# A change to a kernel

A Trainium2 kernel in raw Bass. Each change is traced through the code before it is run; then its result is given, and at the end why.

## The inputs

The reference program's inputs, by name, type and shape:

~~~text
L0_attn_x: float32 [8, 256, 256]
L0_attn_Wqkv: float32 [256, 768]
L0_attn_bqkv: float32 [768]
L0_attn_Wout: float32 [256, 256]
L0_attn_bout: float32 [256]
L0_attn_slopes: float32 [16]
L0_ffn_gate_w: float32 [64, 256]
L0_ffn_w_gate: float32 [64, 96, 256]
L0_ffn_w_up: float32 [64, 96, 256]
L0_ffn_w_down: float32 [64, 256, 96]
L1_attn_slope_rate: float32 [16, 1, 1]
L1_attn_w_qkv: float32 [6144, 256]
L1_attn_w_gate: float32 [2048, 256]
L1_attn_w_out: float32 [256, 2048]
L1_attn_norm_w: float32 [2048]
L1_ffn_w_gate: float32 [1024, 256]
L1_ffn_w_up: float32 [1024, 256]
L1_ffn_w_down: float32 [256, 1024]
~~~

## The kernel

This version passes the check below. Parts that the changes do not touch are left out, as marked.

~~~python
from contextlib import ExitStack
import numpy as np
import concourse.bass as bass
from concourse import mybir
F32 = mybir.dt.float32
F32R = mybir.dt.float32r
BF16 = mybir.dt.bfloat16
I32 = mybir.dt.int32
U32 = mybir.dt.uint32
ALU = mybir.AluOpType
ACT = mybir.ActivationFunctionType
AX = mybir.AxisListType.X
P = 128
NB, SEQ, D = 8, 256, 256
T = NB * SEQ
TB = SEQ // P
DC = D // P
# ... lines 18 to 20 left out
E, TOPK, FE = 64, 8, 96
CAP = 2 * T * TOPK // E
CT = CAP // P
H1, HD1 = 16, 128
C1 = H1 * HD1
FH = 1024
# ... lines 27 to 33 stand in the diff
W1_PIECES = E // 2
# ... lines 35 to 41 stand in the diff
NCONST = _at
def shape_constants():
    p = np.arange(P)[:, None]
    i = np.arange(SEQ)[None, :]
# ... lines 46 to 52 stand in the diff
    put("ones", 1.0)
    put("parity", np.concatenate([(p // HD0) % 2 == 0, (p // HD0) % 2 == 1], 1))
    put("slot0", np.arange(E)[None, :] * CAP + 1.0)
    return c
class Steps:
    def __init__(self, eng, sem, per, turn):
        self.eng, self.sem, self.per, self.base, self.n = eng, sem, per, turn * per, 0
# ... lines 60 to 62 left out
    def settled(self, alone=None):
        self.eng.wait_ge(self.sem, self.base + self.n)
        if alone is not None:
            self.eng.sem_inc(alone, 1)
# ... lines 67 to 73 stand in the diff
            return ctx.enter_context(nc.sbuf_tensor(name, shape, dt))
        def sem(name):
# ... lines 76 to 82 stand in the diff
        D1 = sb("D1", [P, H1, SEQ])
        W1 = sb("W1", [P, W1_WORDS])
        nrm = sb("nrm", [P, H1])
        SLOT = sb("SLOT", [P, NB, TB * TOPK], I32)
        WGT = sb("WGT", [P, NB, TB * TOPK])
        ones_b = sb("ones_b", [P, P], BF16)
        before_b = sb("before_b", [P, P], BF16)
        sel_b = sb("sel_b", [P, TB, E], BF16)
        seen_b = sb("seen_b", [P, TB, E], BF16)
        bn = sb("bn", [P, TB, 6])
        bn2 = sb("bn2", [P, TB, 6])
        mv = sb("mv", [P, TB, 2])
        mv2 = sb("mv2", [P, TB, 2])
        var = sb("var", [P, TB])
# ... lines 97 to 108 stand in the diff
                n = int(np.prod(shape))
                v = tensor[:, at[0]:at[0] + n]
                at[0] += n
                assert at[0] <= tensor.shape[1], at[0]
                if dt != tensor.dtype:
                    v = v.bitcast(dt)
                if len(shape) > 1:
                    names = "abcd"[:len(shape)]
                    v = v.rearrange(f"p ({' '.join(names)}) -> p {' '.join(names)}",
                                    **{n: s for n, s in zip(names, shape)})
                return v
            return take
        def stage(*tensors):
            with ExitStack() as own:
                takes = [region(own.enter_context(nc.sbuf_tensor(name, [P, words], dt)))
# ... lines 124 to 139 stand in the diff
        GW = take([DC, E])
        bqk = take([4])
# ... lines 142 to 168 left out
        take, take_r = stage(("experts", EXPERT_WORDS, F32), ("experts_r", EXPERT_R_WORDS, F32R))
        WE = DC * 2 * FE
        Wraw = [take([WE + D]) for _ in range(2)]
        Whi, Wlo = ([take_r([WE + D], F32R) for _ in range(2)] for _ in range(2))
        all_ids = take([E, CT], I32)
        idx = [take([CT], I32) for _ in range(2)]
        xg = [take([CT, D]) for _ in range(2)]
        xhi, xlo = ([take_r([DC, CAP], F32R) for _ in range(2)] for _ in range(2))
# ... lines 177 to 204 stand in the diff
        a_sel_steps a_ntop a_exp a_selb a_rank_ps a_pos_steps a_slot_steps a_scat a_tok a_ids a_stored a_x1sum
# ... lines 206 to 212 stand in the diff
        S = {n: sem(n) for n in NAMES}
        b_wgu = [sem(f"b_wgu{i}") for i in range(2)]
        b_wdn = [sem(f"b_wdn{i}") for i in range(2)]
# ... lines 216 to 221 stand in the diff
        NSMALL = 6
        B2 = 2
        FIRST_IDS = 4
        LASTB = NB - 1
        block = ctx.enter_context(nc.Block())
# ... lines 227 to 233 stand in the diff
            sp.dma_start(nrm[:], norm1).then_inc(S["norm_loaded"], 16)
            sp.wait_ge(S["small_loaded"], 16 * NSMALL)
            sp.dma_start(X[:, TB:, :], x[:, TB:, :]).then_inc(S["x_loaded"], 16)
            sp.wait_ge(S["no_id_ready"], 1)
            n = no_id.shape[1]
            tab = slot_ids.rearrange("(a p n) o -> a p (n o)", a=E * CAP // (P * n), p=P)
            for a in range(tab.shape[0]):
                sp.dma_start(tab[a], no_id.bitcast(I32)).then_inc(S["table_filled"], 16)
            def store_xhat(b):
                sp.wait_ge(S["a_xh2"], b + 1)
                sp.dma_start(xhat_rows[bass.ds(b * SEQ, SEQ), :].rearrange("(t p) d -> p t d", p=P),
                             xh2).then_inc(S["a_stored"], 16)
# ... lines 246 to 251 stand in the diff
                    "(e p c) o -> p e (c o)", p=P, c=CT)).then_inc(S[loaded], 16)
            def load_expert(e, s):
                after(sp, "b_wlo", e - 1)
                after(sp, "b_dlo", e - 1)
                sp.dma_start(Wraw[s][:, 0:WE], moe_in[bass.ds(e, 1)].rearrange("a p n -> (a p) n")
                             ).then_inc(b_wgu[s], 16)
                sp.dma_start(Wraw[s][0:FE, WE:], moe_down[bass.ds(e, 1)].rearrange("a f d -> (a f) d")
                             ).then_inc(b_wdn[s], 16)
            def store_expert(e, s):
                sp.wait_ge(S["b_ya"], e + 1)
                sp.wait_ge(S["b_yb"], e + 1)
# ... lines 263 to 270 left out
            sp.wait_ge(S["a_ids"], 16 * NB * TB * TOPK)
# ... lines 272 to 274 left out
            def load_layer1(i):
                n = W1_WORDS // W1_PIECES
                sp.dma_start(W1[:, bass.ds(i * n, n)], w1[:, bass.ds(i * n, n)]).then_inc(S["l1_loaded"], 16)
# ... lines 278 to 287 left out
            for s in range(2):
                sp.wait_ge(b_stored[s], 16 * E // 2)
# ... lines 290 to 296 stand in the diff
            pool.wait_ge(S["a_scat"], b + 1)
            pool.tensor_copy(tok, tokens[:, bass.ds(b * TB, TB)]).then_inc(S["a_tok"], 1)
            pool.wait_ge(S["a_tok"], b + 1)
            pool.sem_inc(S["pool_carrier"], 1)
            for c in range(TB * TOPK):
                pool.indirect_dma_start(
                    slot_ids, bass.IndirectOffsetOnAxis(ap=scat[:, c:c + 1].bitcast(U32), axis=0),
                    tok[:, c // TOPK:c // TOPK + 1], None, bounds_check=E * CAP - 1, oob_is_err=False,
                ).then_inc(S["a_ids"], 16)
        def rsqrt(pool, ready, done, v, r, n):
            pool.wait_ge(S[ready], n)
# ... lines 308 to 313 stand in the diff
            rsqrt(pool, "a_var", "a_rstd", var[:], rstd[:], 1)
            pool.memset(qz, 0.0).then_inc(S["cleared"], 1)
            def turn(b, ahead, back, scatter):
                if back:
# ... lines 318 to 325 left out
            pool.wait_ge(S["small_loaded"], 16 * NSMALL)
            pool.wait_ge(S["table_filled"], 16 * (E * CAP // (P * no_id.shape[1])))
# ... lines 328 to 335 left out
            pool.wait_ge(S["a_stored"], 16 * NB)
            pool.wait_ge(S["a_slot_steps"], NB * SLOT_STEPS)
            def gather(e, s):
                if not isinstance(e, int) or e >= B2:
                    pool.wait_ge(S["b_x_ps"], e - 1)
                    pool.wait_ge(b_rows[s], (e - s) * 32)
                    pool.sem_inc(S["pool_carrier"], 1)
# ... lines 343 to 345 left out
                pool.sem_inc(S["pool_carrier"], 1)
                for c in range(CT):
                    pool.indirect_dma_start(
                        xg[s][:, c, :], None, xhat_rows,
                        bass.IndirectOffsetOnAxis(ap=idx[s][:, c:c + 1].bitcast(U32), axis=0),
                        bounds_check=T - 1, oob_is_err=False).then_inc(b_rows[s], 16)
            pool.wait_ge(S["b_first_ids"], 16)
            pool.wait_ge(S["xg_cleared"], 1)
# ... lines 354 to 362 left out
            def slots_of(b):
                pool.tensor_copy(sidx, SLOT[:, b, :] if isinstance(b, int) else
                                 SLOT[:, bass.ds(b, 1), :].rearrange("p a n -> p (a n)")
# ... lines 366 to 379 stand in the diff
                    rsqrt(pool, "d_var", "d_rms", var2[:], rstd2[:], b)
                    rsqrt(pool, "d_var4", "d_rstd4", var2[:], rstd2[:], b)
                if ahead:
                    pool.wait_ge(S["d_comb_steps"], (b + 1) * COMB_STEPS)
                    slots_of(b + 1)
                for h in range(H1):
                    if ahead and h < TOPK:
# ... lines 387 to 394 stand in the diff
                        pool.wait_ge(S["d_sq"], b * H1 + h + 1)
                        if h > 1:
                            pool.wait_ge(S["d_ssq"], b * (H1 - 1) + h - 1)
                        pool.tensor_tensor(ssq, ssq, sq[h % 2], ALU.add).then_inc(S["d_ssq"], 1)
            dturn(0, True, False)
            with pool.Fori(1, LASTB) as b:
                dturn(b, True, True)
            dturn(LASTB, False, True)
            rsqrt(pool, "d_var", "d_rms", var2[:], rstd2[:], NB)
            rsqrt(pool, "d_var4", "d_rstd4", var2[:], rstd2[:], NB)
        @block.tensor
        def _(pe):
            def transpose4(dst, src):
# ... lines 408 to 414 stand in the diff
                after(pe, "a_pos_steps", (b - 2) * POS_STEPS)
                transpose4(bank[0], xhA).then_inc(S["a_xT_ps"], 1)
            def a_query(b):
                pe.wait_ge(S["a_xT"], b + 1)
                if isinstance(b, int) and b == 0:
                    pe.wait_ge(S["w0_loaded"], 16)
# ... lines 421 to 439 left out
            def a_out(b):
                pe.wait_ge(S["a_oT"], b + 1)
                after(pe, "a_q", NG * (b + 2 if not isinstance(b, int) or b < LASTB else NB))
                if isinstance(b, int) and b == 0:
                    pe.wait_ge(S["w0o_loaded"], 32)
# ... lines 445 to 464 left out
            def a_attend(b, g):
# ... lines 466 to 472 left out
                for hh in range(G0):
                    h = g * G0 + hh
                    col = (hh % 2) * SEQ
                    last = g % 2 == 1 and hh == G0 - 1
# ... lines 477 to 501 left out
            def turn(b, front, ahead, back):
# ... lines 503 to 520 left out
                if back:
                    a_logits(b - 1)
                if front:
# ... lines 524 to 527 left out
                if back:
# ... lines 529 to 535 stand in the diff
            a_value(0)
# ... lines 537 to 539 left out
            turn(0, True, True, False)
            turn(1, True, True, True)
            with pe.Fori(2, LASTB) as b:
                turn(b, True, True, True)
            turn(LASTB, True, False, True)
            turn(NB, False, False, True)
            pe.wait_ge(S["a_pos_steps"], NB * POS_STEPS)
            def b_trans(e, s):
                pe.wait_ge(b_rows[s], (e - s) * 32 + 64)
# ... lines 549 to 555 stand in the diff
                pe.wait_ge(S["b_xlo"], 2 * e + 2)
                after(pe, "b_h", e - 1)
                for w in range(2):
                    n = 0
                    for c in range(DC):
                        at = (c * 2 + w) * FE
                        for W, x_ in ((Whi, xhi), (Whi, xlo), (Wlo, xhi)):
                            ins = pe.matmul(bank[2 + 2 * s + w][0:FE, :], W[s][:, at:at + FE], x_[s][:, c, :],
# ... lines 564 to 587 left out
            with pe.Fori(1, E // B2 - 1) as i:
# ... lines 589 to 594 left out
            pe.wait_ge(S["w1o_scaled"], 1)
# ... lines 596 to 606 stand in the diff
                for n in range(8):
# ... lines 608 to 632 stand in the diff
                qk = qkD[h % 2]
# ... lines 634 to 636 left out
            def d_attend(b, h):
                pe.wait_ge(S["d_p"], b * H1 + h + 1)
                pe.wait_ge(S["d_g"], b * H1 + h + 1)
                Ph = PD[h % 2]
# ... lines 641 to 645 left out
            def d_project_out(b, h):
# ... lines 647 to 653 left out
                ins.then_inc(S["d_y_ps"], 1)
# ... lines 655 to 679 stand in the diff
                        if t == 0:
                            pe.wait_ge(S["d_h"], b * HJ + j + 1)
                        ins = pe.matmul(bank[5][:, t * D:(t + 1) * D], hF[:, j, t * P:(t + 1) * P],
                                        WFd[:, j, :], start=(j == 0), stop=(j == HJ - 1))
                ins.then_inc(S["d_dn_ps"], 1)
            def dturn(b, front, back):
                if front:
                    d_trans3(b)
                    d_values(b)
                if back:
                    d_trans4(b - 1)
                    d_ffn(b - 1)
                if front:
                    if back:
                        after(pe, "d_out", b)
                    d_project(b, 0)
                    for h in range(H1):
                        d_scores(b, h)
                        if h + 1 < H1:
                            d_project(b, h + 1)
                        d_attend(b, h)
                        if h:
                            d_project_out(b, h - 1)
                    d_project_out(b, H1 - 1)
                    d_square_sums(b)
# ... lines 705 to 710 left out
        def _(act):
            act.dma_start(slope[:, 0:H0], slopes0.partition_broadcast(P)).then_inc(S["small_loaded"], 16)
            act.dma_start(slope[:, H0:], slopes1.partition_broadcast(P)).then_inc(S["small_loaded"], 16)
            act.dma_start(bqk, b0qk).then_inc(S["small_loaded"], 16)
            act.dma_start(bv, b0v.partition_broadcast(P)).then_inc(S["small_loaded"], 16)
            act.dma_start(bo, b0out.partition_broadcast(P)).then_inc(S["small_loaded"], 16)
            act.dma_start(tokens[:], ids).then_inc(S["small_loaded"], 16)
            act.wait_ge(S["consts_loaded"], 16)
            act.wait_ge(S["nslope_ready"], 1)
# ... lines 720 to 726 left out
            def copy(dst, src, ready, n, done):
                act.wait_ge(S[ready], n)
                nc.scalar.activation(dst, src, ACT.Copy).then_inc(S[done], 1)
            def split(a, n=DC):
                return a.rearrange("p (a b) -> p a b", a=n)
# ... lines 732 to 766 left out
            def turn(b, front, ahead, back):
# ... lines 768 to 792 left out
            act.wait_ge(S["a_slot_steps"], NB * SLOT_STEPS)
            act.wait_ge(S["a_stored"], 16 * NB)
            act.wait_ge(S["a_ids"], 16 * NB * TB * TOPK)
            def b_copy(e, s):
                after(act, "b_gu_ps", 2 * e - 2)
                act.wait_ge(S["b_x_ps"], e + 1)
                for c in range(DC):
                    nc.scalar.activation(xhi[s][:, c, :], bank[c][:, :], ACT.Copy).then_inc(S["b_xhi"], 1)
            def b_gate_up(e, s):
                act.wait_ge(b_wgu[s], (e - s) * 8 + 16)
                after(act, "b_gu_ps", 2 * e - 2)
                nc.scalar.activation(Whi[s][:, 0:WE], Wraw[s][:, 0:WE], ACT.Copy).then_inc(S["b_whi"], 1)
            def b_down(e, s):
                act.wait_ge(b_wdn[s], (e - s) * 8 + 16)
                after(act, "b_y_ps", 2 * e - 2)
                nc.scalar.activation(Whi[s][0:FE, WE:], Wraw[s][0:FE, WE:], ACT.Copy).then_inc(S["b_dhi"], 1)
# ... lines 809 to 836 left out
            with act.Fori(1, E // B2 - 1) as i:
# ... lines 838 to 841 left out
            b_result(E - 1, 1)
# ... lines 843 to 865 stand in the diff
                                     ACT.Silu).then_inc(S["d_qk"], 1)
# ... lines 867 to 872 stand in the diff
                elif h > 1:
# ... lines 874 to 877 left out
                nc.scalar.activation(ssq if h == 0 else sq[h % 2], bank[5 + h % 2][:, SEQ:2 * SEQ],
# ... lines 879 to 897 stand in the diff
            nc.vector.memset(vz, 0.0).then_inc(S["cleared_v"], 1)
            nc.vector.memset(seen_b[:], 0.0)
            def decay(dst, ready, done):
                for g in range(4):
                    hs = slice(4 * g, 4 * g + 4)
                    dve.wait_ge(S[ready], g + 1)
                    ins = nc.vector.tensor_tensor(dst[:, hs, :], dst[:, hs, :],
                                                  causal.unsqueeze(1).broadcast_to([P, 4, SEQ]), ALU.mult)
                ins.then_inc(S[done], 1)
            def variances(src, bn_, mv_, var_, steps_sem, per, turn, var_done):
                st = Steps(dve, S[steps_sem], per, turn)
# ... lines 909 to 916 left out
            def scale_rows(src, dst, mv_, rstd_, turn, rstd_done, free, done):
                for name, n in free:
                    after(dve, name, n)
                dve.wait_ge(S[rstd_done], turn + 1)
# ... lines 921 to 924 left out
            def normalize(src, dst, bn_, mv_, var_, rstd_, steps_sem, per, turn, var_done, rstd_done, free, done):
                variances(src, bn_, mv_, var_, steps_sem, per, turn, var_done)
# ... lines 927 to 934 left out
            def a_vals(b, m):
# ... lines 936 to 938 left out
                for t in range(TB):
                    dst = vz[:, t, m * n:(m + 1) * n, :].rearrange("p a b -> p (a b)")
                    dst = bass.AP(dst.tensor, dst.offset, [dst.ap[0], [P + HD0, n], [1, HD0]])
# ... lines 942 to 970 left out
            def a_select(b):
# ... lines 972 to 976 left out
                dve.sem_inc(S["dve_carrier"], 1)
# ... lines 978 to 1042 left out
            def turn(b, stats, front, ahead, back, back2):
# ... lines 1044 to 1072 left out
            dve.wait_ge(S["x_first"], 16)
            a_stats(0)
            a_norm(0)
            dve.wait_ge(S["small_loaded"], 16 * NSMALL)
            nc.vector.tensor_scalar(nslope[:], slope[:], -1.0, None, ALU.mult).then_inc(S["nslope_ready"], 1)
            dve.wait_ge(S["consts_loaded"], 16)
# ... lines 1079 to 1082 left out
            nc.vector.tensor_copy(ones_b[:], ones).then_inc(S["bf_ready"], 1)
            nc.vector.tensor_copy(before_b[:], const("before")).then_inc(S["bf_ready"], 1)
# ... lines 1085 to 1087 left out
            dve.wait_ge(S["x_loaded"], 16)
# ... lines 1089 to 1100 left out
            dve.wait_ge(S["a_ids"], 16 * NB * TB * TOPK)
            dve.wait_ge(S["a_stored"], 16 * NB)
            def b_copy(e, s):
                after(dve, "b_gu_ps", 2 * e - 2)
                for c in range(DC):
                    dve.wait_ge(S["b_xhi"], 2 * e + c + 1)
                    nc.vector.tensor_tensor(xlo[s][:, c, :], bank[c][:, :], xhi[s][:, c, :].bitcast(F32),
                                            ALU.subtract).then_inc(S["b_xlo"], 1)
            def b_gate_up(e, s):
                dve.wait_ge(S["b_whi"], e + 1)
                after(dve, "b_gu_ps", 2 * e - 2)
                nc.vector.tensor_tensor(Wlo[s][:, 0:WE], Wraw[s][:, 0:WE], Whi[s][:, 0:WE].bitcast(F32),
                                        ALU.subtract).then_inc(S["b_wlo"], 1)
            def b_down(e, s):
                dve.wait_ge(S["b_dhi"], e + 1)
                after(dve, "b_y_ps", 2 * e - 2)
                nc.vector.tensor_tensor(Wlo[s][0:FE, WE:], Wraw[s][0:FE, WE:], Whi[s][0:FE, WE:].bitcast(F32),
                                        ALU.subtract).then_inc(S["b_dlo"], 1)
# ... lines 1119 to 1123 left out
            def b_rest(e, s):
                dve.wait_ge(S["b_hhi"], e + 1)
                after(dve, "b_y_ps", 2 * e - 2)
                nc.vector.tensor_tensor(hlo[s][0:FE, :], hB[s][0:FE, :], hhi[s][0:FE, :].bitcast(F32),
                                        ALU.subtract).then_inc(S["b_hlo"], 1)
# ... lines 1129 to 1145 left out
            ins.then_inc(S["xg_cleared"], 1)
# ... lines 1147 to 1154 left out
            with dve.Fori(1, E // B2 - 1) as i:
# ... lines 1156 to 1158 left out
            b_result(E - 2, 0)
            b_result(E - 1, 1)
# ... lines 1161 to 1167 stand in the diff
            ins.then_inc(S["w1o_scaled"], 1)
            def d_combine(b, k):
                for t in range(TB):
                    c = t * TOPK + k
                    dve.wait_ge(d_row[c], b * 16 + 16)
                if k:
                    dve.wait_ge(S["d_comb_steps"], b * COMB_STEPS + TB * k)
# ... lines 1175 to 1181 stand in the diff
                after(dve, "d_comb_steps", b * COMB_STEPS)
                nc.vector.tensor_scalar(wcur[:], WGT[:, b, :] if isinstance(b, int) else
                                        WGT[:, bass.ds(b, 1), :].rearrange("p a n -> p (a n)"),
                                        1.0, None, ALU.mult).then_inc(S["d_wcur"], 1)
                dve.wait_ge(S["d_wcur"], b + 1)
            def d_norm3(b):
                dve.wait_ge(S["d_comb_steps"], (b + 1) * COMB_STEPS)
# ... lines 1189 to 1192 left out
            def d_mask(b, h):
# ... lines 1194 to 1196 left out
                nc.vector.tensor_tensor(PD[h % 2][:, 0:2, :].rearrange("p a b -> p (a b)"), s[:, 0:SEQ],
                                        D1[:, h, :], ALU.mult)
                nc.vector.tensor_tensor(PD[h % 2][:, 2, :], s[:, SEQ:SEQ + P], D1[:, h, 0:P],
                                        ALU.mult).then_inc(S["d_p"], 1)
            def d_gate(b, h):
                dve.wait_ge(S["d_sq"], b * H1 + h + 1)
                after(dve, "d_y_ps", b * H1 + h - 1)
# ... lines 1204 to 1214 stand in the diff
                                                         op0=ALU.mult, op1=ALU.add)
                ins.then_inc(S["d_x3"], 1)
# ... lines 1217 to 1238 stand in the diff
                            d_weights(b + 1)
                        if ahead and 2 <= h < 2 + TOPK:
                            d_combine(b + 1, h - 2)
# ... lines 1242 to 1247 stand in the diff
            d_norm3(0)
            dturn(0, True, True, False)
            dturn(1, True, True, True)
            with dve.Fori(2, LASTB) as b:
                dturn(b, True, True, True)
            dturn(LASTB, False, True, True)
            dturn(NB, False, False, True)
# ... lines 1255 to 1257 left out
COMB_STEPS = TB * TOPK
def _chunks(a):
    return np.ascontiguousarray(a.reshape(-1, P, a.shape[1]).transpose(1, 0, 2))
def kernel(**inputs):
    import concourse.bacc as _bacc
# ... lines 1263 to 1270 stand in the diff
    ins = {
        "x": a["L0_attn_x"].reshape(T // P, P, D).transpose(1, 0, 2),
        "consts": shape_constants(),
        "ids": np.arange(T, dtype=np.int32).reshape(T // P, P).T,
        "w0": _chunks(a["L0_attn_Wqkv"]),
        "b0qk": bqkv[:2 * D].reshape(4, P).T,
        "b0v": bqkv[2 * D:],
        "w0out": _chunks(a["L0_attn_Wout"]),
        "b0out": a["L0_attn_bout"],
        "slopes0": a["L0_attn_slopes"],
        "gatew": _chunks(a["L0_ffn_gate_w"].T),
        "moe_in": gu,
# ... lines 1283 to 1292 stand in the diff
    for name, v in ins.items():
        v = np.ascontiguousarray(v)
        arrays[f"in_{name}"] = v
        args.append(nc.dram_tensor(f"in_{name}", v.shape, mybir.dt.from_np(v.dtype), kind="ExternalInput").ap())
    args.append(nc.dram_tensor("out_0", (T, D), F32, kind="ExternalOutput").ap())
    args.append(nc.dram_tensor("xhat_rows", (T, D), F32, kind="Internal").ap())
    args.append(nc.dram_tensor("slot_ids", (E * CAP, 1), I32, kind="Internal").ap())
    args.append(nc.dram_tensor("y_rows", (E * CAP, D), F32, kind="Internal").ap())
# ... lines 1301 to 1303 left out
~~~

## The check

Each version is built for the chip and then run in the instruction-level simulator with its race detector on. The run must end, and the outputs must be finite and agree with the reference within bounds. A version can fail by a data race, a semaphore race, a deadlock, NaN or inf, wrong values, a read of memory that it has not written, or a refusal by the build. The simulator fills memory that was never written with NaN and refuses most reads of bytes that still belong to an earlier tile.

## Change 1, to the kernel above

~~~diff
--- before.py
+++ after.py
@@ -27,7 +27,11 @@
 HJ = FH // P
 EPS_LN, EPS_RMS = 1e-5, 1e-6
 LOWEST = -3.0e38
-STAGE_WORDS = 16500
+VG = C1 // 512
+RING = 4
+STAGE_WORDS = 16900
+LAYER1_WORDS = 11400
+LAYER1_R_WORDS = 4 * DC * 512 + 4 * DC * SEQ
 EXPERT_WORDS = 2 * (DC * 2 * FE + D) + (E + 2) * CT + 4 * CT * D + 2 * CAP
 EXPERT_R_WORDS = 4 * (DC * 2 * FE + D) + 4 * DC * CAP + 4 * CAP
 W1_WORDS = DC * C1 * 4 + H1 * D + 3 * HJ * D
@@ -35,7 +39,7 @@
 DROPPED = 65536.0
 CONSTS = {}
 _at = 0
-for _name, _n in (("ident", P), ("dist", SEQ), ("causal", SEQ), ("before", P), ("ones", P),
+for _name, _n in (("dist", SEQ), ("causal", SEQ), ("before", P), ("ones", P),
                   ("parity", 2), ("slot0", E)):
     CONSTS[_name] = (_at, _at + _n)
     _at += _n
@@ -46,7 +50,6 @@
     c = np.zeros((P, NCONST), np.float32)
     def put(name, a):
         c[:, CONSTS[name][0]:CONSTS[name][1]] = a
-    put("ident", p == np.arange(P)[None, :])
     put("dist", np.maximum(i - p, 0))
     put("causal", i >= p)
     put("before", p < np.arange(P)[None, :])
@@ -67,7 +70,7 @@
     def end(self):
         assert self.n == self.per, (self.n, self.per)
 def build(nc, x, consts, ids, w0, b0qk, b0v, w0out, b0out, slopes0, gatew, moe_in, moe_down,
-          slopes1, w1, norm1, out,
+          slopes1, w1, norm1, identity, out,
           xhat_rows, slot_ids, y_rows):
     with ExitStack() as ctx:
         def sb(name, shape, dt=F32):
@@ -76,7 +79,8 @@
             return ctx.enter_context(nc.semaphore(name))
         bank = [ctx.enter_context(nc.psum_tensor(f"bank{i}", [P, 512], F32)) for i in range(8)]
         X = sb("X", [P, T // P, D])
-        cst = sb("cst", [P, NCONST])
+        ident = sb("ident", [P, P])
+        one = sb("one", [P, 1])
         tokens = sb("tokens", [P, T // P], I32)
         slope = sb("slope", [P, H0 + H1])
         nslope = sb("nslope", [P, H0 + H1])
@@ -97,12 +101,7 @@
         var2 = sb("var2", [P, TB])
         rstd = sb("rstd", [P, TB])
         rstd2 = sb("rstd2", [P, TB])
-        def const(name):
-            a, b = CONSTS[name]
-            return cst[:, a:b]
         half = sb("half", [P, TB])
-        ident, dist, causal = const("ident"), const("dist"), const("causal")
-        parity, slot0, ones = const("parity"), const("slot0"), const("ones")
         def region(tensor):
             at = [0]
             def take(shape, dt=F32):
@@ -124,16 +123,20 @@
                          for name, words, dt in tensors]
             return takes if len(takes) > 1 else takes[0]
         take = region(W1)
-        W1v = take([DC, C1])
-        W1qk = take([DC, H1, 2, HD1])
-        W1g = take([DC, H1, HD1])
+        W1v = take([VG, DC * 512])
+        W1h = take([H1, DC * 3 * HD1])
         W1o = take([H1, D])
-        WF = take([DC, 2, FH])
+        WF = take([HJ, DC * 2 * P])
         WFd = take([HJ, D])
         take = region(W1)
         vz = take([TB, H0, P])
         qz = take([H0, SEQ])
         take = stage(("layer0", STAGE_WORDS, F32))
+        cst = take([NCONST])
+        def const(name):
+            a, b = CONSTS[name]
+            return cst[:, a:b]
+        dist, causal, parity, slot0, ones = (const(n) for n in ("dist", "causal", "parity", "slot0", "ones"))
         D0 = take([H0, SEQ])
         W0 = take([DC, 3 * D])
         W0o = take([DC, D])
@@ -177,28 +180,27 @@
         hB = [take([CAP]) for _ in range(2)]
         hhi, hlo = ([take_r([CAP], F32R) for _ in range(2)] for _ in range(2))
         yo = [take([CT, D]) for _ in range(2)]
-        take = stage(("layer1", STAGE_WORDS, F32))
-        rows = take([TB * TOPK, D])
+        take, take_r = stage(("layer1", LAYER1_WORDS, F32), ("layer1_r", LAYER1_R_WORDS, F32R))
+        rows = take([TB * RING, D])
         sidx = take([TB * TOPK], I32)
         comb = take([TB, D])
         xh3 = take([TB, D])
-        x3T = take([DC, SEQ])
+        Whi1, Wlo1 = ([take_r([DC * 512], F32R) for _ in range(2)] for _ in range(2))
+        x3hi, x3lo, x4hi, x4lo = (take_r([DC, SEQ], F32R) for _ in range(4))
         qkD = [take([2, SEQ]) for _ in range(2)]
         vD = take([TB, C1])
         wcur = take([TB * TOPK])
         PD = [take([3, P]) for _ in range(2)]
+        sgF = [p.rearrange("p a b -> p (a b)")[:, 0:SEQ] for p in PD]
         gD = [take([SEQ]) for _ in range(2)]
         goD = [take([SEQ]) for _ in range(2)]
         sq = [take([SEQ]) for _ in range(2)]
         ssq = take([SEQ])
         x3 = take([TB, D])
         xh4 = xh3
-        x4T = take([DC, SEQ])
-        sgF = [take([SEQ]) for _ in range(2)]
         hF = rows.rearrange("p a b -> p (a b)")[:, 0:HJ * SEQ].rearrange("p (a b) -> p a b", a=HJ)
-        outs = take([TB, D])
         NAMES = """
-        x_first x_loaded consts_loaded small_loaded w0_loaded w0o_loaded norm_loaded table_filled no_id_ready xg_cleared nslope_ready decay0_exp
+        x_first x_loaded ident_loaded consts_loaded small_loaded w0_loaded w0o_loaded norm_loaded table_filled no_id_ready xg_cleared nslope_ready decay0_exp
         decay1_exp decay0_ready decay1_ready setup_dve bf_ready cleared cleared_v half_ready
         a_xhat a_xT_ps a_xT a_q_ps a_k_ps a_v_ps a_q a_k a_v a_sc_ps a_prob a_pv_ps a_oT
         a_out_ps a_x1 a_xh2 a_x2T_ps a_x2T a_log_ps a_logit a_ln_steps a_var a_rstd a_ln2_steps a_var2 a_rstd2
@@ -206,7 +208,7 @@
         b_first_ids b_all_ids b_idx b_x_ps b_xhi b_xlo b_whi b_wlo b_dhi b_dlo
         b_gu_ps b_silu b_h b_hhi b_hlo b_y_ps b_ya b_yb
         l1_loaded w1o_scaled dve_carrier pool_carrier
-        d_sidx d_wcur d_comb_steps d_ln3_steps d_var3 d_rstd3 d_xh3 d_x3T_ps d_x3T d_v_ps d_v
+        d_sidx d_wcur d_comb_steps d_ln3_steps d_var3 d_rstd3 d_xh3 d_x3T_ps d_x3T d_x3lo d_x4lo d_whi d_wlo d_v_ps d_v
         d_qk_ps d_qk d_g_ps d_g d_s_ps d_p d_o_ps d_go d_sq d_ssq d_y_ps d_ssq_ps d_var d_rms d_x3
         d_ln4_steps d_var4 d_rstd4 d_xh4 d_x4T_ps d_x4T d_h_ps d_sg d_h d_dn_ps d_out d_stored
         """.split()
@@ -216,6 +218,26 @@
         b_rows = [sem(f"b_rows{i}") for i in range(2)]
         b_stored = [sem(f"b_stored{i}") for i in range(2)]
         d_row = [sem(f"d_row{i}") for i in range(TB * TOPK)]
+        def row_at(t, k):
+            return t * RING + k % RING
+        V_USE, F_USE, H_USE, USES = 0, VG, VG + HJ, VG + HJ + H1
+        def use_number(turn, i):
+            if isinstance(turn, int) and turn == 0:
+                return i if i < F_USE else i - HJ
+            n = turn * USES + (i - HJ)
+            return n - VG if isinstance(turn, int) and turn == NB else n
+        def uses(front, back):
+            return [i for i in range(USES) if (back if F_USE <= i < H_USE else front)]
+        def two_ahead(turn, i, front, back):
+            now = uses(front, back)
+            last = isinstance(turn, int) and turn >= LASTB
+            line = now + ([] if not front else uses(False, True)[:2] if last else uses(True, True)[:2])
+            k = now.index(i) + 2
+            if k >= len(line):
+                return None
+            return (turn if k < len(now) else turn + 1), line[k]
+        def raw_weights(i):
+            return W1v[:, i, :] if i < F_USE else W1h[:, i - H_USE, :] if i >= H_USE else WF[:, i - F_USE, :]
         def after(eng, name, value):
             if not isinstance(value, int) or value > 0:
                 eng.wait_ge(S[name], value)
@@ -227,7 +249,8 @@
         @block.sync
         def _(sp):
             sp.dma_start(X[:, 0:TB, :], x[:, 0:TB, :]).then_inc(S["x_first"], 16)
-            sp.dma_start(cst[:], consts).then_inc(S["consts_loaded"], 16)
+            sp.dma_start(ident[:], identity).then_inc(S["ident_loaded"], 16)
+            sp.dma_start(cst, consts).then_inc(S["consts_loaded"], 16)
             sp.dma_start(W0, w0).then_inc(S["w0_loaded"], 16)
             sp.dma_start(W0o, w0out).then_inc(S["w0o_loaded"], 16)
             sp.dma_start(GW, gatew).then_inc(S["w0o_loaded"], 16)
@@ -246,6 +269,7 @@
             with sp.Fori(0, NB) as b:
                 store_xhat(b)
             sp.wait_ge(S["a_scat"], NB)
+            sp.wait_ge(S["decay1_ready"], 1)
             sp.wait_ge(S["a_stored"], 16 * NB)
             def load_ids(first, last, loaded):
                 sp.dma_start(all_ids[:, first:last, :], slot_ids[first * CAP:last * CAP, :].rearrange(
@@ -290,7 +314,7 @@
             with sp.Fori(0, NB) as b:
                 sp.wait_ge(S["d_out"], b + 1)
                 sp.dma_start(out[bass.ds(b * SEQ, SEQ), :].rearrange("(t p) d -> p t d", p=P),
-                             outs).then_inc(S["d_stored"], 16)
+                             x3).then_inc(S["d_stored"], 16)
             sp.wait_ge(S["d_stored"], 16 * NB)
         def a_scatter(pool, b):
             after(pool, "a_ids", b * (16 * TB * TOPK))
@@ -308,6 +332,7 @@
             pool.tensor_tensor(r, v, half[:, 0:TB], ALU.pow).then_inc(S[done], 1)
         @block.gpsimd
         def _(pool):
+            pool.memset(one[:], 1.0)
             pool.memset(half[:], -0.5).then_inc(S["half_ready"], 1)
             pool.memset(no_id, 1.0).then_inc(S["no_id_ready"], 1)
             pool.wait_ge(S["half_ready"], 1)
@@ -366,14 +391,20 @@
                                  ).then_inc(S["d_sidx"], 1)
                 pool.wait_ge(S["d_sidx"], b + 1)
                 pool.sem_inc(S["pool_carrier"], 1)
-            def gather_row(c):
+            def gather_rows(b, k):
+                if k >= RING:
+                    pool.wait_ge(S["d_comb_steps"], b * COMB_STEPS + TB * (k - RING + 1))
+                    pool.sem_inc(S["pool_carrier"], 1)
+                for t in range(TB):
+                    gather_row(t * TOPK + k, row_at(t, k))
+            def gather_row(c, at):
                 pool.indirect_dma_start(
-                    rows[:, c, :], None, y_rows,
+                    rows[:, at, :], None, y_rows,
                     bass.IndirectOffsetOnAxis(ap=sidx[:, c:c + 1].bitcast(U32), axis=0),
                     bounds_check=E * CAP - 1, oob_is_err=False).then_inc(d_row[c], 16)
             slots_of(0)
-            for c in range(TB * TOPK):
-                gather_row(c)
+            for k in range(TOPK):
+                gather_rows(0, k)
             rsqrt(pool, "d_var3", "d_rstd3", var[:], rstd[:], 1)
             def dturn(b, ahead, back):
                 if back:
@@ -387,8 +418,7 @@
                         if h == 0 and back:
                             pool.wait_ge(S["d_dn_ps"], b)
                             pool.sem_inc(S["pool_carrier"], 1)
-                        for t in range(TB):
-                            gather_row(t * TOPK + h)
+                        gather_rows(b + 1, h)
                     if ahead and h == 11:
                         rsqrt(pool, "d_var3", "d_rstd3", var[:], rstd[:], b + 2)
                     if h > 0:
@@ -408,7 +438,7 @@
                 for c in range(DC):
                     for t in range(TB):
                         ins = pe.transpose(dst[:, c * SEQ + t * P:c * SEQ + (t + 1) * P],
-                                           src[:, t, c * P:(c + 1) * P], ident)
+                                           src[:, t, c * P:(c + 1) * P], ident[:])
                 return ins
             def a_trans(b):
                 pe.wait_ge(S["a_xhat"], b + 1)
@@ -529,7 +559,7 @@
                     a_rank(b - 1)
                 if front:
                     a_attend(b, 3)
-            pe.wait_ge(S["consts_loaded"], 16)
+            pe.wait_ge(S["ident_loaded"], 16)
             a_trans(0)
             a_query(0)
             a_key(0)
@@ -549,7 +579,7 @@
                 after(pe, "b_xlo", 2 * e)
                 for c in range(DC):
                     for t in range(CT):
-                        ins = pe.transpose(bank[c][:, t * P:(t + 1) * P], xg[s][:, t, c * P:(c + 1) * P], ident)
+                        ins = pe.transpose(bank[c][:, t * P:(t + 1) * P], xg[s][:, t, c * P:(c + 1) * P], ident[:])
                 ins.then_inc(S["b_x_ps"], 1)
             def b_hidden(e, s):
                 pe.wait_ge(S["b_wlo"], e + 1)
@@ -596,11 +626,11 @@
             pe.wait_ge(S["l1_loaded"], 16 * W1_PIECES)
             def d_trans3(b):
                 pe.wait_ge(S["d_xh3"], b + 1)
-                after(pe, "d_x4T", b - 1)
+                after(pe, "d_x4lo", b - 1)
                 after(pe, "d_var", b)
                 transpose4(bank[0], xh3).then_inc(S["d_x3T_ps"], 1)
             def d_values(b):
-                pe.wait_ge(S["d_x3T"], b + 1)
+                pe.wait_ge(S["d_x3lo"], b + 1)
                 after(pe, "d_go", b * H1)
                 after(pe, "d_sq", b * H1)
                 after(pe, "d_out", b - 1)
@@ -608,25 +638,31 @@
                     t, g = n % 2, n // 2
                     if n >= 6:
                         pe.wait_ge(S["d_v"], b * 8 + n - 5)
-                    for c in range(DC):
-                        ins = pe.matmul(bank[1 + n % 6][:, :], x3T[:, c, t * P:(t + 1) * P],
-                                        W1v[:, c, g * 512:(g + 1) * 512], start=(c == 0), stop=(c == DC - 1))
+                    if t == 0:
+                        pe.wait_ge(S["d_wlo"], use_number(b, V_USE + g) + 1)
+                    s = g % 2
+                    for k, (c, x_, W) in enumerate((c, x_, W) for c in range(DC) for x_, W in (
+                            (x3hi, Whi1), (x3hi, Wlo1), (x3lo, Whi1))):
+                        ins = pe.matmul(bank[1 + n % 6][:, :], x_[:, c, t * P:(t + 1) * P],
+                                        W[s][:, c * 512:(c + 1) * 512], start=(k == 0), stop=(k == 3 * DC - 1))
                     ins.then_inc(S["d_v_ps"], 1)
+            def three_passes(out, s, step, at, hi, lo):
+                for k, (c, W, x_) in enumerate((c, W, x_) for c in range(DC) for W, x_ in (
+                        (Whi1, hi), (Whi1, lo), (Wlo1, hi))):
+                    ins = pe.matmul(out, W[s][:, c * step + at:c * step + at + P], x_[:, c, :],
+                                    start=(k == 0), stop=(k == 3 * DC - 1))
+                return ins
             def d_project(b, h):
                 after(pe, "d_qk", b * H1 + h - 1)
                 if h == 0:
                     pe.wait_ge(S["d_v"], b * 8 + 8)
+                pe.wait_ge(S["d_wlo"], use_number(b, H_USE + h) + 1)
                 for w in range(2):
-                    for c in range(DC):
-                        ins = pe.matmul(bank[1 + h % 2][:, w * SEQ:(w + 1) * SEQ], W1qk[:, c, h, w, :],
-                                        x3T[:, c, :], start=(c == 0), stop=(c == DC - 1))
+                    ins = three_passes(bank[1 + h % 2][:, w * SEQ:(w + 1) * SEQ], h % 2, 3 * P, w * P, x3hi, x3lo)
                 ins.then_inc(S["d_qk_ps"], 1)
                 after(pe, "d_sq", b * H1 + h - 1)
                 after(pe, "d_go", b * H1 + h - 1)
-                for c in range(DC):
-                    ins = pe.matmul(bank[5 + h % 2][:, 0:SEQ], W1g[:, c, h, :], x3T[:, c, :],
-                                    start=(c == 0), stop=(c == DC - 1))
-                ins.then_inc(S["d_g_ps"], 1)
+                three_passes(bank[5 + h % 2][:, 0:SEQ], h % 2, 3 * P, 2 * P, x3hi, x3lo).then_inc(S["d_g_ps"], 1)
             def d_scores(b, h):
                 pe.wait_ge(S["d_qk"], b * H1 + h + 1)
                 after(pe, "d_p", b * H1 + h - 1)
@@ -655,25 +691,24 @@
             def d_square_sums(b):
                 pe.wait_ge(S["d_ssq"], (b + 1) * (H1 - 1))
                 for t in range(TB):
-                    ins = pe.matmul(bank[0][:, t:t + 1], ssq[:, t * P:(t + 1) * P], ones[:, 0:1],
+                    ins = pe.matmul(bank[0][:, t:t + 1], ssq[:, t * P:(t + 1) * P], one[:],
                                     start=True, stop=True)
                 ins.then_inc(S["d_ssq_ps"], 1)
             def d_trans4(b):
                 pe.wait_ge(S["d_xh4"], b + 1)
-                after(pe, "d_x3T", b + 2 if not isinstance(b, int) or b < LASTB else NB)
+                after(pe, "d_x3lo", b + 2 if not isinstance(b, int) or b < LASTB else NB)
                 transpose4(bank[0], xh4).then_inc(S["d_x4T_ps"], 1)
             def d_ffn(b):
-                pe.wait_ge(S["d_x4T"], b + 1)
+                pe.wait_ge(S["d_x4lo"], b + 1)
                 for j in range(HJ):
                     if j == 0:
                         after(pe, "d_v", b * 8 + 16 if not isinstance(b, int) or b < LASTB else NB * 8)
                     if j >= 4:
                         pe.wait_ge(S["d_h"], b * HJ + j - 3)
+                    pe.wait_ge(S["d_wlo"], use_number(b + 1, F_USE + j) + 1)
                     for w in range(2):
-                        for c in range(DC):
-                            ins = pe.matmul(bank[1 + j % 4][:, w * SEQ:(w + 1) * SEQ],
-                                            WF[:, c, w, j * P:(j + 1) * P], x4T[:, c, :],
-                                            start=(c == 0), stop=(c == DC - 1))
+                        ins = three_passes(bank[1 + j % 4][:, w * SEQ:(w + 1) * SEQ], j % 2, 2 * P, w * P,
+                                           x4hi, x4lo)
                     ins.then_inc(S["d_h_ps"], 1)
                 for t in range(TB):
                     for j in range(HJ):
@@ -843,23 +878,32 @@
             for s in range(2):
                 act.wait_ge(b_stored[s], 16 * E // 2)
             act.wait_ge(S["b_yb"], E)
-            def d_front(b):
+            def split_weights(turn, i):
+                W = raw_weights(i)
+                nc.scalar.activation(Whi1[i % 2][:, 0:W.shape[1]], W, ACT.Copy).then_inc(S["d_whi"], 1)
+            def refill(turn, i, front, back):
+                if two_ahead(turn, i, front, back):
+                    split_weights(*two_ahead(turn, i, front, back))
+            def d_front(b, back):
                 after(act, "d_y_ps", b * H1)
-                copy(x3T, split(bank[0][:, :]), "d_x3T_ps", b + 1, "d_x3T")
+                copy(x3hi, split(bank[0][:, :]), "d_x3T_ps", b + 1, "d_x3T")
                 for n in range(8):
                     t, g = n % 2, n // 2
                     act.wait_ge(S["d_v_ps"], b * 8 + n + 1)
                     nc.scalar.activation(vD[:, t, g * 512:(g + 1) * 512], bank[1 + n % 6][:, :],
                                          ACT.Silu).then_inc(S["d_v"], 1)
-            def d_back(b):
+                    if t == TB - 1:
+                        refill(b, V_USE + g, True, back)
+            def d_back(b, front):
                 after(act, "d_h_ps", b * HJ)
-                copy(x4T, split(bank[0][:, :]), "d_x4T_ps", b + 1, "d_x4T")
+                copy(x4hi, split(bank[0][:, :]), "d_x4T_ps", b + 1, "d_x4T")
                 for j in range(HJ):
                     act.wait_ge(S["d_h_ps"], b * HJ + j + 1)
                     if j > 1:
                         act.wait_ge(S["d_h"], b * HJ + j - 1)
                     nc.scalar.activation(sgF[j % 2], bank[1 + j % 4][:, 0:SEQ], ACT.Silu).then_inc(S["d_sg"], 1)
-            def d_silu(b, h):
+                    refill(b + 1, F_USE + j, front, True)
+            def d_silu(b, h, back):
                 after(act, "d_s_ps", b * H1 + h - 1)
                 act.wait_ge(S["d_qk_ps"], b * H1 + h + 1)
                 nc.scalar.activation(qkD[h % 2][:, :, :], bank[1 + h % 2][:, :].rearrange("p (a b) -> p a b", a=2),
@@ -867,6 +911,7 @@
                 act.wait_ge(S["d_g_ps"], b * H1 + h + 1)
                 after(act, "d_go", b * H1 + h - 1)
                 nc.scalar.activation(gD[h % 2], bank[5 + h % 2][:, 0:SEQ], ACT.Tanh, scale=0.5).then_inc(S["d_g"], 1)
+                refill(b, H_USE + h, True, back)
             def d_square(b, h):
                 if h == 0:
                     after(act, "d_ssq_ps", b)
@@ -879,19 +924,23 @@
                                      ACT.Square).then_inc(S["d_sq"], 1)
             def dturn(b, front, back):
                 if front:
-                    d_front(b)
-                if back:
-                    d_back(b - 1)
-                if front:
-                    d_silu(b, 0)
+                    d_front(b, back)
+                if back:
+                    d_back(b - 1, front)
+                if front:
+                    d_silu(b, 0, back)
                     for h in range(H1):
                         if h + 1 < H1:
-                            d_silu(b, h + 1)
+                            d_silu(b, h + 1, back)
                         d_square(b, h)
+            act.wait_ge(S["l1_loaded"], 16 * W1_PIECES)
+            for i in range(2):
+                split_weights(0, V_USE + i)
             dturn(0, True, False)
             dturn(1, True, True)
-            with act.Fori(2, NB) as b:
+            with act.Fori(2, LASTB) as b:
                 dturn(b, True, True)
+            dturn(LASTB, True, True)
             dturn(NB, False, True)
         @block.vector
         def _(dve):
@@ -1161,7 +1210,26 @@
             for s in range(2):
                 dve.wait_ge(b_stored[s], 16 * E // 2)
             dve.wait_ge(S["b_ya"], E)
+            def low_part(dst, src, hi):
+                return nc.vector.tensor_tensor(dst, src, hi.bitcast(F32), ALU.subtract)
+            def split_weights(turn, i):
+                W = raw_weights(i)
+                dve.wait_ge(S["d_whi"], use_number(turn, i) + 1)
+                low_part(Wlo1[i % 2][:, 0:W.shape[1]], W, Whi1[i % 2][:, 0:W.shape[1]]).then_inc(S["d_wlo"], 1)
+            def refill(turn, i, front, back):
+                if two_ahead(turn, i, front, back):
+                    split_weights(*two_ahead(turn, i, front, back))
+            def d_low3(b):
+                after(dve, "d_y_ps", b * H1)
+                dve.wait_ge(S["d_x3T"], b + 1)
+                low_part(x3lo, bank[0][:, :].rearrange("p (a b) -> p a b", a=DC), x3hi).then_inc(S["d_x3lo"], 1)
+            def d_low4(b):
+                after(dve, "d_h_ps", b * HJ)
+                dve.wait_ge(S["d_x4T"], b + 1)
+                low_part(x4lo, bank[0][:, :].rearrange("p (a b) -> p a b", a=DC), x4hi).then_inc(S["d_x4lo"], 1)
             dve.wait_ge(S["l1_loaded"], 16 * W1_PIECES)
+            for i in range(2):
+                split_weights(0, V_USE + i)
             dve.wait_ge(S["norm_loaded"], 16)
             for h in range(H1):
                 ins = nc.vector.tensor_scalar(W1o[:, h, :], W1o[:, h, :], nrm[:, h:h + 1], 0.5, ALU.mult, ALU.mult)
@@ -1175,7 +1243,7 @@
                 for t in range(TB):
                     c = t * TOPK + k
                     nc.vector.scalar_tensor_tensor(
-                        out=comb[:, t, :], in0=rows[:, c, :], scalar=wcur[:, c:c + 1],
+                        out=comb[:, t, :], in0=rows[:, row_at(t, k), :], scalar=wcur[:, c:c + 1],
                         in1=xtile(b, t) if k == 0 else comb[:, t, :],
                         op0=ALU.mult, op1=ALU.add).then_inc(S["d_comb_steps"], 1)
             def d_weights(b):
@@ -1204,11 +1272,13 @@
                 nc.vector.scalar_tensor_tensor(out=goD[h % 2], in0=gD[h % 2], scalar=1.0,
                                                in1=bank[5 + h % 2][:, SEQ:2 * SEQ], op0=ALU.add,
                                                op1=ALU.mult).then_inc(S["d_go"], 1)
-            def d_residual(b):
+            def d_mean_square(b):
                 dve.wait_ge(S["d_ssq_ps"], b + 1)
                 nc.vector.tensor_scalar(var2[:], bank[0][:, 0:TB], 1.0 / C1, EPS_RMS, ALU.mult,
                                         ALU.add).then_inc(S["d_var"], 1)
+            def d_residual(b):
                 dve.wait_ge(S["d_rms"], b + 1)
+                after(dve, "d_stored", b * 16)
                 for t in range(TB):
                     ins = nc.vector.scalar_tensor_tensor(out=x3[:, t, :], in0=bank[7][:, t * D:(t + 1) * D],
                                                          scalar=rstd2[:, t:t + 1], in1=xtile(b, t),
@@ -1217,22 +1287,32 @@
                 dve.wait_ge(S["d_x3"], b + 1)
                 normalize(lambda t: x3[:, t, :], xh4, bn2, mv2, var2, rstd2, "d_ln4_steps", 4, b, "d_var4",
                           "d_rstd4", (("d_x3T_ps", b + 2 if not isinstance(b, int) or b < LASTB else NB),), "d_xh4")
-            def d_ffn(b):
+            def d_ffn(b, front):
                 for j in range(HJ):
                     dve.wait_ge(S["d_sg"], b * HJ + j + 1)
                     if j == 0:
                         after(dve, "d_dn_ps", b)
                     nc.vector.tensor_tensor(hF[:, j, :], sgF[j % 2], bank[1 + j % 4][:, SEQ:2 * SEQ],
                                             ALU.mult).then_inc(S["d_h"], 1)
+                    refill(b + 1, F_USE + j, front, True)
                 dve.wait_ge(S["d_dn_ps"], b + 1)
-                after(dve, "d_stored", b * 16)
-                nc.vector.tensor_tensor(outs, bank[5][:, :].rearrange("p (a b) -> p a b", a=TB), x3,
+                nc.vector.tensor_tensor(x3, bank[5][:, :].rearrange("p (a b) -> p a b", a=TB), x3,
                                         ALU.add).then_inc(S["d_out"], 1)
             def dturn(b, ahead, front, back):
                 if back:
+                    d_mean_square(b - 1)
+                if front:
+                    d_low3(b)
+                if back:
                     d_residual(b - 1)
-                    d_ffn(b - 1)
-                if front:
+                if front:
+                    for g in range(VG):
+                        refill(b, V_USE + g, True, back)
+                if back:
+                    d_low4(b - 1)
+                    d_ffn(b - 1, front)
+                if front:
+                    refill(b, H_USE, True, back)
                     for h in range(H1):
                         d_mask(b, h)
                         if ahead and h == 1:
@@ -1242,6 +1322,8 @@
                         if ahead and h == 11:
                             d_norm3(b + 1)
                         d_gate(b, h)
+                        if h + 1 < H1:
+                            refill(b, H_USE + h + 1, True, back)
             d_weights(0)
             for k in range(TOPK):
                 d_combine(0, k)
@@ -1263,8 +1345,11 @@
     from concourse.bass_utils import run_bass_kernel_spmd as _run
     a = {k: np.asarray(v) for k, v in inputs.items()}
     w_qkv = a["L1_attn_w_qkv"].reshape(H1, 3, HD1, D)
-    w_qk = w_qkv[:, :2].transpose(3, 0, 1, 2).reshape(D, -1)
-    w_v = w_qkv[:, 2].reshape(C1, D).T
+    w_v = w_qkv[:, 2].reshape(VG, 512, DC, P).transpose(3, 0, 2, 1)
+    w_head = np.concatenate([w_qkv[:, :2], a["L1_attn_w_gate"].reshape(H1, 1, HD1, D)], 1)
+    w_head = w_head.reshape(H1, 3, HD1, DC, P).transpose(4, 0, 3, 1, 2)
+    w_ffn = np.stack([a["L1_ffn_w_gate"], a["L1_ffn_w_up"]])
+    w_ffn = w_ffn.reshape(2, HJ, P, DC, P).transpose(4, 1, 3, 0, 2)
     bqkv = a["L0_attn_bqkv"]
     gu = np.stack([a["L0_ffn_w_gate"], a["L0_ffn_w_up"]], 1)
     gu = gu.reshape(E, 2, FE, DC, P).transpose(0, 4, 3, 1, 2).reshape(E, P, -1)
@@ -1283,10 +1368,9 @@
         "moe_down": a["L0_ffn_w_down"].transpose(0, 2, 1),
         "slopes1": a["L1_attn_slope_rate"].reshape(H1),
         "w1": np.concatenate([v.reshape(P, -1) for v in (
-            _chunks(w_v), _chunks(w_qk), _chunks(a["L1_attn_w_gate"].T), _chunks(a["L1_attn_w_out"].T),
-            np.stack([_chunks(a["L1_ffn_w_gate"].T), _chunks(a["L1_ffn_w_up"].T)], 2),
-            _chunks(a["L1_ffn_w_down"].T))], 1),
+            w_v, w_head, _chunks(a["L1_attn_w_out"].T), w_ffn, _chunks(a["L1_ffn_w_down"].T))], 1),
         "norm1": a["L1_attn_norm_w"].reshape(H1, P).T,
+        "identity": np.eye(P, dtype=np.float32),
     }
     nc = _bacc.Bacc("TRN2", target_bir_lowering=False, num_devices=1)
     arrays, args = {}, []
~~~

### Trace

1. Hunks in order.
- Constants: VG=4, RING=4, layer-0 stage 16900 words, layer-1 stages 11400 and 6144 words.
- `ident` leaves `cst` for its own tensor and `ident_loaded`; `one` is new; `cst` moves into the layer-0 stage.
- W1 is regrouped per use (W1v, W1h, WF).
- Layer 1: `rows` shrinks to 8 rows; `Whi1/Wlo1`, `x3hi/x3lo`, `x4hi/x4lo` are added; `sgF` aliases `PD`; `outs` is replaced by `x3`.
- New semaphores `d_x3lo d_x4lo d_whi d_wlo` and use-order helpers.
- sp: waits on `decay1_ready`, stores `x3`.
- Pool: `one` memset, `gather_rows`.
- PE: three-pass float32r matmuls.
- ACT/DVE: splits and refills; DVE's back half is reordered.
- Host: new layouts and `identity`.

2. Space. Persistent bytes per partition: X 16384, ident 512, one 4, tokens 64, slope and nslope 256 (with H0=16, inferred from four groups of four), D1 16384, W1 26624*4=106496, nrm 64, SLOT and WGT 1024, four bf16 tensors 1024, bn/mv 128, five small vectors 40: 142380. The largest stage is layer 1: (11400+6144)*4=70176. The sum is 212556, against about 212,800. It fits with about 250 bytes spare, before any alignment padding, which no printed line shows. Takes in `layer1` add to 11296 of 11400, and in `layer1_r` to 4096+2048=6144 exactly. Layer 0 gains 834 words but its cap only 400; its full list is left out, so that sum cannot be formed.

3. `cst` in a reused stage: is anything still reading it when the experts overwrite it? sp now waits `decay1_ready` before `load_ids`, and every expert load follows that. DVE's decay waits for ACT's exponentials, so reads of `dist` are covered as well. Pool's expert gathers follow `b_first_ids`. PE reads `ident[:]` after `ident_loaded`. The decay1 call itself is in left-out lines.

4. `one`: Pool writes it before `half`, whose completion Pool awaits. PE reads it after `d_ssq`, a much later Pool increment. Written before read.

5. Host layout. W1v is `transpose(3,0,2,1)` giving (P,4,2,512), matching `c*512`. W1h is (P,16,2,3,128), matching `step=3*P`, offsets 0, P, 2P. WF is (P,8,2,2,128), matching `step=2*P`. Words: 4096+12288+4096+4096+2048=26624, equal to W1_WORDS. `identity` is last in `ins`, before `out`, as in the signature.

6. Use numbers: USES=28. Turn 0: V 0..3, H 12..27 to 4..19. Turn 1: 28+0-8=20, up to 47. Turn 7 ends at 196+19=215. Turn 8, F=4: 224-4-4=216. No gap appears. Buffer parity alternates across 3→12, 11→12, 27→0 and 27→4. Turn 7 selects `uses(False,True)[:2]`=[4,5]; turn 8 returns None at j=6,7. ACT's loop is now `Fori(2, LASTB)` so that turn 7 is an int there too, as in DVE.

7. Can a split overwrite a buffer PE still reads? For V, ACT refills at t=1 after `d_v_ps >= b*8+n+1`, which covers both t. For F, it does so after `d_h_ps`; for H, after both `d_qk_ps` and `d_g_ps`. PE started only after `d_wlo`, so DVE's read of the old `Whi1` had ended. DVE writes `Wlo1` after `d_whi` of the new use, which ACT issued after the same PE wait. Each overwrite is ordered.

8. Deadlock, turn b in the middle. DVE: mean square gives `d_var`=b; PE `d_trans3` waits `d_x4lo >= b-1` and `d_var`; ACT copies; DVE `d_low3`. PE `d_values` uses V0 and V1 at once; V2 needs DVE's refill after `d_residual`. That residual needs Pool's `d_rms`, `d_rstd4`, the store and `d_x3T_ps >= b+1`, none of them behind `d_values`. F0 and F1 are split by ACT after V2 and V3. In the FFN, use j+2 is split after `d_h_ps` of j; its low part follows DVE's product j. H0 and H1 come at j=6,7.

9. Heads: does DVE's early `refill(b, H_USE)` block? It awaits use 14, which ACT splits in `d_silu(b,0)`, fed by PE's project 0, itself waiting `d_out >= b`, already reached. Project 2 needs use 14, so it can run before gate 1. Use 15 follows gate 0, and `d_silu(1)` precedes `d_square(0)`. At h=14 the refill awaits ACT's `d_silu(15)`, which precedes `d_square(14)`, awaited by gate 14. Turn 0 follows the same order from H0. No cycle appears.

10. Ring: slot `t*4+k%4`. Gather k=4 waits `b*16+2`, which is both combines of k=0; k=7 waits `b*16+8`. In dturn Pool at h=4 waits on DVE's combine at h=2, which needs nothing from Pool's later trips. `hF` is 8*256=2048 words, exactly all of `rows`; the next gathers wait `d_dn_ps >= b`, and `hF` is written after all combines of the turn. Those two waits, with Pool's `d_comb_steps` wait before `slots_of(b + 1)`, close the gathers' side.

11. `sgF` over `PD`: ACT's write follows `d_h_ps` of this turn. The Trainium skill's TensorE page states that matmuls complete in program order, so PE's earlier reads of PD are finished. DVE's next `d_mask` follows its own products and `d_dn_ps`.

12. `x3` in place: the store waits `d_out`; the next `d_residual(b)` waits `d_stored >= b*16`, covering blocks 0..b-1. In `d_ffn` the add reads and writes the same elements after `d_x3` and normalization.

13. Bank 0 has a second reader. `d_low3` finishes before `d_trans4` (`d_x3lo >= b+2`, in its own index). `d_low4` finishes before `d_ffn`, hence before the square sums. x3hi/x3lo overwrites wait `d_y_ps`; x4 ones wait the earlier `d_h_ps`.

14. Operands: both matmul operands are F32R tiles written by ACT or DVE, in the shape the expert code uses. DVE's `low_part` has one PSUM input at most, as the PSUM page of the Trainium skill demands. Stationary width is 128, moving width 256 or 512 within one bank. Groups in one bank run one after another, so a second start costs nothing. Three passes drop only low times low.

15. No fault follows from the printed lines. The riskiest new access is the `Whi1` refill, closed by ACT's waits on `d_v_ps`, `d_h_ps` and `d_g_ps`. The remaining doubt is space: about 250 bytes and the unseen layer-0 sum. The forecast is a pass, with a build refusal as the next possibility.

Verdict before the run: it passes the check (chance of passing: 82 in 100).

### Result

The version passed the check.

## Why change 1 passed

A near version deadlocked:

~~~text
DeadlockException: Deadlock detected!
simulate(): machine quiescent with 33 timeline(s) still parked — deadlock:
  core 0 I-2505: parked on SemWait { wait: SyncWait { sync_type: semaphore, id: 208, ant_name: Some("d_var"), wait_mode: sem_ge_imm, wait_value: Some(1), wait_reg: None }, receive_overhead_ns: 29 }
  core 0 I-4799: parked on SemWait { wait: SyncWait { sync_type: semaphore, id: 188, ant_name: Some("d_x3T_ps"), wait_mode: sem_ge_imm, wait_value: Some(2), wait_reg: None }, receive_overhead_ns: 8 }
[cut]
~~~

From that version to this one:

~~~diff
--- before.py
+++ after.py
@@ -1273,8 +1273,9 @@
                                                in1=bank[5 + h % 2][:, SEQ:2 * SEQ], op0=ALU.add,
                                                op1=ALU.mult).then_inc(S["d_go"], 1)
-            def d_residual(b):
+            def d_mean_square(b):
                 dve.wait_ge(S["d_ssq_ps"], b + 1)
                 nc.vector.tensor_scalar(var2[:], bank[0][:, 0:TB], 1.0 / C1, EPS_RMS, ALU.mult,
                                         ALU.add).then_inc(S["d_var"], 1)
+            def d_residual(b):
                 dve.wait_ge(S["d_rms"], b + 1)
                 after(dve, "d_stored", b * 16)
@@ -1299,4 +1300,6 @@
                                         ALU.add).then_inc(S["d_out"], 1)
             def dturn(b, ahead, front, back):
+                if back:
+                    d_mean_square(b - 1)
                 if front:
                     d_low3(b)
~~~

The tightest place is DVE's order at the top of `dturn`. Bank 0 holds block b-1's square sums, so PE's `d_trans3(b)` runs `after(pe, "d_var", b)` before transposing into it. Only DVE raises `d_var`, in `d_mean_square`. `d_low3(b)` waits for `d_x3T` at b+1; ACT's `copy(x3hi, ...)` raises it only after `d_x3T_ps` reaches b+1, which `d_trans3(b)` gives.

The passing version calls `d_mean_square(b - 1)` before `d_low3(b)`. It needs only `d_ssq_ps` at b, which PE gave at the end of its previous turn.

In the near version that instruction was the start of `d_residual`, after `d_low3`. At turn 1 the cycle is: DVE in `d_low3(1)` on `d_x3T >= 2`, ACT on `d_x3T_ps >= 2`, PE on `d_var >= 1`.

The message shows waits with those values, `d_var` 1 and `d_x3T_ps` 2. It names no engines and is cut: I-2505 is likely PE's `d_trans3(1)`, and I-4799 likely ACT's copy. The deciding rule comes from the code: an engine cannot reach an increment placed behind a wait that depends on it.

On a chip. No chip run of this version is shown, and a pass in the simulator leaves that open.

The trace in hindsight. The forecast was right. Step 8 decided it: "mean square gives `d_var`=b; PE `d_trans3` waits" on it, then ACT's copy, then `d_low3`. That is the order the near version broke, though step 15 named the `Whi1` refill as riskiest.

Step 10 is false in "`hF` is written after all combines of the turn". In `dturn(b)`, `d_ffn(b - 1)` precedes the loop with `d_combine(b + 1, h - 2)`; `hF` follows the previous turn's combines of block b. The conclusion stands, since the new gathers wait for `d_dn_ps`.

Step 2's sums recount to 212556 bytes, but use an inferred H0=16. Step 3 rests partly on left-out calls. The pass settles the build's space doubt, including the unseen layer-0 sum.

To carry over. When a change adds a wait to one engine's stream, list the increments issued after it there and check whether what the wait needs depends on one of them; here `d_var` had to be raised before `d_low3`.
